# A change to a kernel

A Trainium2 kernel in raw Bass. Each change is traced through the code before it is run; then its result is given, and at the end why.

## The inputs

The reference program's inputs, by name, type and shape:

~~~text
x: float32 [4, 512, 512]
ctx_1024: float32 [4, 512, 256]
L0_xattn_Wq: float32 [512, 512]
L0_xattn_bq: float32 [512]
L0_xattn_Wk: float32 [256, 512]
L0_xattn_bk: float32 [512]
L0_xattn_Wv: float32 [256, 512]
L0_xattn_bv: float32 [512]
L0_xattn_Wkv_dca: float32 [256, 1024]
L0_xattn_bkv_dca: float32 [1024]
L0_xattn_qn_w: float32 [32]
L0_xattn_qn_b: float32 [32]
L0_xattn_kn_w: float32 [32]
L0_xattn_kn_b: float32 [32]
L0_xattn_kn_dca_w: float32 [32]
L0_xattn_kn_dca_b: float32 [32]
L0_xattn_Wo: float32 [512, 512]
L0_xattn_bo: float32 [512]
L0_ffn_Wr: float32 [512, 7]
L0_ffn_br: float32 [7]
L0_ffn_gate_bias: float32 [7]
L0_ffn_Wup: float32 [7, 512, 512]
L0_ffn_bup: float32 [7, 512]
L0_ffn_Wgate: float32 [7, 512, 512]
L0_ffn_bgate: float32 [7, 512]
L0_ffn_Wdown: float32 [7, 512, 512]
L0_ffn_bdown: float32 [7, 512]
L0_ffn_Wsu: float32 [512, 512]
L0_ffn_bsu: float32 [512]
L0_ffn_Wsg: float32 [512, 512]
L0_ffn_bsg: float32 [512]
L0_ffn_Wsd: float32 [512, 512]
L0_ffn_bsd: float32 [512]
~~~

## The kernel

This version passes the check below. Parts that the changes do not touch are left out, as marked.

~~~python
from contextlib import ExitStack
import numpy as np
import concourse.bass as bass
from concourse import mybir
F32 = mybir.dt.float32
F16 = mybir.dt.float16
BF16 = mybir.dt.bfloat16
I32 = mybir.dt.int32
U32 = mybir.dt.uint32
ALU = mybir.AluOpType
ACT = mybir.ActivationFunctionType
AX = mybir.AxisListType
ds = bass.ds
P = 128
B = 4
S = 512
D = 512
C = 256
H = 16
HD = D // H
NDCA = 16
NMAIN = S - NDCA
TB = S // P
NT = B * TB
KD = D // P
KC = C // P
CH = D // P
E = 7
NM = 3
TOP = 2
NBLK = (B * S * TOP + E * (P - 1)) // P
NSLOT = NBLK * P
NFIRST = 8
# ... lines 34 to 43 left out
SLOTS = HEAD_GROUP
MAX_EARLY = 2
# ... lines 46 to 51 stand in the diff
        return
    eng.wait_ge(sem, value)
class Map:
    def __init__(self, nc, base, limit):
        self.nc, self.at, self.limit = nc, base, limit
    def __call__(self, name, shape, dt):
        size = int(np.prod(shape[1:])) * (2 if dt in (F16, BF16) else 4)
        t = self.nc.alloc_sbuf_tensor_at(name, shape, dt, offset=self.at)
        self.at += -(-size // 32) * 32
        assert self.at <= self.limit, (name, self.at, self.limit)
        return t
def build(nc, t, out, upto=99, dbg=None):
    ctx = ExitStack()
    mine = []
    def sem(name):
        mine.append(nc.alloc_semaphore(name=name))
        return mine[-1]
# ... lines 69 to 72 left out
    def dram(name, shape, dt):
        return nc.dram_tensor(name, shape, dt, kind="Internal").ap()
    with ctx:
# ... lines 76 to 89 stand in the diff
        O_BYTES = B * KD * 2 * S * 2
        CONST = 2848 + 256 + 2 * HD * 4 + 2 * 32
        const = Map(nc, SBUF_HI - CONST, SBUF_HI)
# ... lines 93 to 97 left out
        slot = const("slot", [P, TOP, NT], I32)
        prob = const("prob", [P, TOP, NT], F32)
        pmat = const("pmat", [P, NT, 3, E + 1], F32)
        blk_k = const("blk_k", [P, NBLK], I32)
        blk_w = const("blk_w", [P, NBLK], I32)
        ws_tile = const("ws_tile", [P, 1], F32)
# ... lines 104 to 109 stand in the diff
        wo = nc.alloc_sbuf_tensor_at("wo", [P, 2, KD, D], F16, offset=WO_AT)
        V_AT = (WO_AT - V_BYTES) // 32 * 32
        v_all = nc.alloc_sbuf_tensor_at("v_all", [P, VSEG, B * H, HD], F32, offset=V_AT)
        O_AT = V_AT - O_BYTES
        oT_all = nc.alloc_sbuf_tensor_at("oT_all", [P, B, KD, 2, S], F16, offset=O_AT)
        zero = nc.alloc_sbuf_tensor_at("zero", [P, D], F32, offset=O_AT + (B - 1) * KD * 2 * S * 2)
        half_sb = Map(nc, SBUF_LO, V_AT)
        q_st = half_sb("q_st", [P, 2, 2, CH, PAIR * P], F16)
        k_st = half_sb("k_st", [P, 2, 2, CH, PAIR * P], F16)
        HALVES_AT = half_sb.at
        STK_AT = SBUF_LO + E_EARLY * PER_E
        stk_sb = Map(nc, STK_AT, STK_AT + 2 * SLOTS * S * 2)
        q_stk = stk_sb("q_stk", [P, SLOTS, S], F16)
        k_stk = stk_sb("k_stk", [P, SLOTS, S], F16)
        A_RAW_AT = stk_sb.at
        a_raw = nc.alloc_sbuf_tensor_at("a_raw", [P, 2, D], F32, offset=A_RAW_AT)
        late_heads = Map(nc, O_AT + (B - 1) * KD * 2 * S * 2 + 2 * S * 2, O_AT + O_BYTES)
        q_hi = late_heads("q_hi", [P, 2, S], F16)
        k_hi = late_heads("k_hi", [P, 2, S], F16)
        nm = nc.alloc_sbuf_tensor_at("nm", [P, TB, HEAD_GROUP, HD], BF16, offset=O_AT - P * TB * 2)
# ... lines 130 to 132 left out
        qk_stored = [[sem(f"{x}_stored{k}") for k in range(2)] for x in "qk"]
        x0_loaded = sem("x0_loaded")
# ... lines 135 to 140 stand in the diff
        seen_max = sem("a_max")
        xs_zeroed = sem("xs_zeroed")
# ... lines 143 to 149 left out
        def split_half(pool, raw, loaded, arrived, k, half, m, n, piece):
            x = (k % E if isinstance(k, int) else k) * 2 + half
            hi, lo = (w_exp[:, ds(x, 1), m, y, :, :].rearrange("p o k n -> p (o k n)") for y in range(2))
# ... lines 153 to 164 left out
        def scale_half(act, raw, loaded, arrived, k, half, m, n, piece):
            hi = w_exp[:, k % E * 2 + half, m, 0, :, :]
# ... lines 167 to 186 left out
def project(nc, t, sem, g_):
    ident, ident_b, ones, v_all, m_main, m_dca, wo = (
        g_[k] for k in ("ident", "ident_b", "ones", "v_all", "m_main", "m_dca", "wo"))
    q_dram, k_dram = g_["q_dram"], g_["k_dram"]
    sb = Map(nc, g_["HALVES_AT"], g_["V_AT"])
# ... lines 192 to 195 left out
    wq = sb("wq", [P, 2, KD, D], F16)
    assert sb.at == g_["STK_AT"]
    sb = Map(nc, g_["STK_AT"] + 2 * SLOTS * S * 2, g_["V_AT"])
    wkv = sb("wkv", [P, 2, KC, 2 * D], F16)
    wdca = sb("wdca", [P, 2, KC, 2 * D], F16)
# ... lines 201 to 206 left out
    x_in = sb("x_in", [P, 2, D], F32)
# ... lines 208 to 215 left out
    xT = sb("xT", [P, 2, 2, KD, P], F16)
    cT = sb("cT", [P, 2, 2, KC, P], F16)
    cTm = sb("cTm", [P, 2, KC, P], F16)
    cTd = sb("cTd", [P, 2, KC, P], F16)
# ... lines 220 to 226 left out
    assert sb.at <= g_["O_AT"] - P * TB * 2
    sb = Map(nc, g_["O_AT"], g_["O_AT"] + 3 * KD * 2 * S * 2)
# ... lines 229 to 233 left out
    names = """consts masks sel wq_ld wkv_ld wdca_ld b_loaded a_loaded w_sum b_sum wq_cent w_cent bq_cent b_cent w_16 wq_hi w_hi wq_lo wkv_lo w_lo aff_t aff
        stats aggr veps sd_r rs_r xn_r xT_t cT_t xT_h cT_h xT_l cT_l q_mm k_mm v_mm q_ev k_ev v_ev
        sq_r hv_s hv_r hs_r hr_r qn_r kn_r wo_ld wo_hi wo_16 wo_lo qT_t kT_t qa_r ka_r q_h k_h q_l k_l"""
    s = {n: sem("p_" + n) for n in names.split()}
    x_ld = [sem("p_x_loaded0"), sem("p_x_loaded1")]
    c_ld = [sem("p_c_loaded0"), sem("p_c_loaded1")]
    st_q, st_k = g_["qk_stored"]
    with ExitStack() as ps:
# ... lines 242 to 249 left out
        def load(sp, b, j):
            if isinstance(b, int):
                b, j = b + j // TB, j % TB
            else:
                b, j = (b + 1, j - TB) if j >= TB else (b, j)
            g = g_of(b, j)
            at_least(sp, s["xn_r"], g - 1)
            sp.dma_start(x_in[:, j % 2], t["x"][b, j * P:(j + 1) * P, :] if isinstance(b, int)
                         else t["x"].rearrange("b s d -> (b s) d")[ds(g * P, P), :]).then_inc(x_ld[j % 2], 16)
            at_least(sp, s["cT_t"], g - 1)
            sp.dma_start(c_in[:, j % 2], t["ctx_1024"].rearrange("b s d -> (b s) d")[ds(g * P, P), :]).then_inc(c_ld[j % 2], 16)
        def store(sp, b, j):
# ... lines 262 to 265 left out
            for buf, dst, hi, lo, done in ((q_st, q_dram, "q_h", "q_l", st_q), (k_st, k_dram, "k_h", "k_l", st_k)):
# ... lines 267 to 283 left out
        def first_heads(sp):
            for q in st_q + st_k:
                sp.wait_ge(q, 3 * 16 * (B - 1))
# ... lines 287 to 293 left out
        def _(sp):
# ... lines 295 to 305 left out
            for kv in range(2):
                dst = w_view(bkv[P - NDCA:P, 1, :], True)[:, :, kv, :]
                src = t["L0_xattn_bkv_dca"][kv * D:(kv + 1) * D].rearrange("(h d) -> h d", d=HD)
                sp.dma_start(dst, src.partition_broadcast(NDCA)).then_inc(s["b_loaded"], 16)
# ... lines 310 to 329 left out
        def _(pool):
# ... lines 331 to 358 left out
            for i in range(2):
# ... lines 360 to 364 left out
                while width:
                    pool.wait_ge(s["b_sum"], 6 * i + k)
                    dst = b_half[:, :, 0:width] if width > 1 else total.unsqueeze(2)
                    pool.tensor_tensor(dst, b_half[:, :, 0:width], b_half[:, :, width:2 * width], ALU.add).then_inc(s["b_sum"], 1)
# ... lines 369 to 409 left out
        def _(act):
# ... lines 411 to 413 left out
            def front(b, j):
# ... lines 415 to 417 left out
                act.activation(xT[:, j % 2, 0], psX.rearrange("p (k n) -> p k n", n=P), ACT.Copy).then_inc(s["xT_h"], 1)
# ... lines 419 to 499 left out
        def _(dve):
# ... lines 501 to 512 left out
            def front_a(b, j):
                g = g_of(b, j)
                dve.wait_ge(x_ld[j % 2], 16 * (b * (TB // 2) + j // 2 + 1))
                dve.bn_stats(st[:, j % 2], x_in[:, j % 2]).then_inc(s["stats"], 1)
# ... lines 517 to 529 left out
            def front_c(b, j):
                g = g_of(b, j)
                dve.wait_ge(s["xT_h"], g + 1)
                dve.tensor_tensor(xT[:, j % 2, 1], psX.rearrange("p (k n) -> p k n", n=P), xT[:, j % 2, 0],
                                  ALU.subtract).then_inc(s["xT_l"], 1)
# ... lines 535 to 652 left out
        def _(pe):
# ... lines 654 to 666 left out
            def product(dst, terms):
                for n, (a, w) in enumerate(terms):
                    ins = pe.matmul(dst, a, w, start=(n == 0), stop=(n == len(terms) - 1))
                return ins
            def passes(a, w, cols, chunks):
                return [(a[:, x, c, :], w[:, y, c, cols]) for c in range(chunks) for x, y in ((0, 0), (1, 0), (0, 1))]
            def mid(b, j):
                g = g_of(b, j)
                pe.wait_ge(s["xT_l"], g + 1)
# ... lines 676 to 682 left out
                else:
                    product(psQ, passes(xT[:, j % 2], wq, slice(0, D), KD)).then_inc(s["q_mm"], 1)
# ... lines 685 to 688 left out
                for dst, ev, mm, cols in ((psK, "k_ev", "k_mm", slice(0, D)), (psV, "v_ev", "v_mm", slice(D, 2 * D))):
# ... lines 690 to 694 left out
                    product(dst[:, :], terms).then_inc(s[mm], 1)
# ... lines 696 to 705 left out
            def early_scores(i):
# ... lines 707 to 711 left out
                for h in range(HEAD_GROUP):
                    at = slice(h * HD, (h + 1) * HD)
# ... lines 714 to 739 left out
def attend(nc, t, sem, g_):
    ident, ident_b, ones, v_all, oT_all, wo, q_stk, k_stk, q_hi, k_hi, nm, zero, loaded, hi_loaded = (
        g_[k] for k in "ident ident_b ones v_all oT_all wo q_stk k_stk q_hi k_hi nm zero stk_loaded hi_loaded".split())
# ... lines 743 to 752 left out
    sb = Map(nc, g_["A_RAW_AT"] + 2 * D * 4, g_["O_AT"] - P * TB * 2)
# ... lines 754 to 764 left out
    with ExitStack() as ps:
# ... lines 766 to 779 left out
        def _(sp):
# ... lines 781 to 785 left out
            for u in range(N):
# ... lines 787 to 801 left out
                if 0 <= n < NBLK:
                    sp.dma_start(g_["xs_dram"][n * P:(n + 1) * P, :], zero[:, :]).then_inc(g_["xs_zeroed"], 16)
# ... lines 804 to 807 left out
        def _(pool):
# ... lines 809 to 815 left out
            def load(n):
                m, k, half = early[n]
                g_["load_half"](pool, raw[:, :, :], raw_ld, k, half, m)
# ... lines 819 to 942 left out
        def _(pe):
            def scores(p, i):
# ... lines 945 to 947 left out
                for h in range(G):
                    at = slice(h * HD, (h + 1) * HD)
                    ins = pe.matmul(psS[:, h], q_hi[at, p % 2, i * P:(i + 1) * P], k_hi[at, p % 2, :], start=True, stop=True, tile_position=(h * HD, 0))
# ... lines 951 to 964 left out
            def four(dst, stationary, gr, moving, first, last):
                for j in range(G):
                    n = gr * G + j
                    ins = pe.matmul(dst[j * HD:(j + 1) * HD, :], stationary(n), moving(n), start=first, stop=last, tile_position=(0, j * HD))
# ... lines 969 to 1034 left out
def output(nc, t, sem, g_):
    w_exp, ident, oT_all, wo, slot, prob, pmat, blk_k, blk_w, b_up, b_gate = (
        g_[k] for k in "w_exp ident oT_all wo slot prob pmat blk_k blk_w b_up b_gate".split())
    low = Map(nc, SBUF_LO + E_EARLY * g_["PER_E"], g_["O_AT"])
    xn2 = low("xn2", [P, NT, D], F32)
    XT_AT = low.at
    xT_all = low("xT_all", [P, B, KD, 2, S], F16)
# ... lines 1042 to 1054 left out
    oh = [low(f"oh{k}", R, F32) for k in range(TOP)]
    top = low("top", [P, NT], F32)
    sel = low("sel_l", [P, TOP, NT], F32)
    mx = low("r_mx", [P, NT], F32)
    ex = low("r_ex", [P, TOP, NT], F32)
    den = low("r_den", [P, NT], F32)
    ph16 = low("ph16", [P, NT, E + 1], F16)
# ... lines 1062 to 1066 left out
    slot_f = low("slot_f", [P, TOP, NT], F32)
# ... lines 1068 to 1070 left out
    mid = Map(nc, g_["O_AT"], g_["V_AT"])
    XT = KD * 2 * S * 2
    again = [Map(nc, XT_AT + b * XT, XT_AT + (b + 1) * XT) for b in range(3)]
    u = [mid("f_u0", [P, KD, S], F32), again[0]("f_u1", [P, KD, S], F32)]
# ... lines 1075 to 1081 stand in the diff
    x1 = sb("o_x1", [P, 3, D], F32)
    x1_again = sb("o_x1_again", [P, 3, D], F32)
# ... lines 1084 to 1091 left out
    names = """r_loaded bo_copied br_loaded col_loaded xb_r x1_r stats aggr veps sd_r rs_r xn_r nT_t nT_c r_mm logit
        xT_h xT_l u_mm u_r u_h u_l g_mm silu g_r g_h g_l d_mm d_r
        const0 const1 iota member prefix exp_in exp slots probs"""
    s = {n: sem("o_" + n) for n in names.split()}
# ... lines 1096 to 1107 stand in the diff
        return x.unsqueeze(2).broadcast_to(R)
    with ExitStack() as ps:
# ... lines 1110 to 1116 left out
        def nth_chunk(kind, grp, c):
            return KD * ORDER.index((kind, grp)) + c
        def chunk_bank(kind, grp, c):
            return ring[nth_chunk(kind, grp, c) % len(ring)]
        @block.sync
        def _(sp):
            x_rows = t["x"].rearrange("b s d -> (b s) d")
            def load(n):
                at_least(sp, s["x1_r"], n - 2)
                sp.dma_start(x_in[:, n % 3], x_rows[n * P:(n + 1) * P, :]).then_inc(x_ld[n % 3], 16)
            load(1)
            load(2)
# ... lines 1129 to 1133 left out
            for n in range(NT + 1):
# ... lines 1135 to 1137 left out
                if n + 3 < NT:
                    load(n + 3)
            def again(m):
                sp.wait_ge(x1_st[m % 3], 16 * (m // 3 + 1))
                at_least(sp, s["d_r"], m - 2)
# ... lines 1143 to 1163 stand in the diff
            pool.memset(ones[:, :], 1.0).then_inc(s["const1"], 1)
            pool.iota(ramp_i[:, :], pattern=[[-1, E]], base=E, channel_multiplier=0).then_inc(s["iota"], 1)
# ... lines 1166 to 1169 left out
            for n in range(1, NT):
                if n == 1:
                    pool.wait_ge(s["bo_copied"], 1)
                pool.wait_ge(x_ld[n % 3], 16 * (n // 3 + (n % 3 > 0)))
                pool.tensor_tensor(x_in[:, n % 3], x_in[:, n % 3], bo[:, :], ALU.add).then_inc(s["xb_r"], 1)
# ... lines 1175 to 1177 left out
            for k in range(TOP):
                for n in range(NT):
                    place = NT * k + n
                    landed = scattered[place % IN_FLIGHT]
                    at_least(pool, landed, 16 * (place // IN_FLIGHT))
                    pool.indirect_dma_start(g_["xs_dram"], bass.IndirectOffsetOnAxis(ap=slot[:, k, n:n + 1], axis=0),
                                            xn2[:, n, :], None).then_inc(landed, 16)
            for landed in scattered:
                pool.wait_ge(landed, 16 * TOP * NT // IN_FLIGHT)
        @block.scalar
        def _(act):
# ... lines 1189 to 1191 left out
            def turned(n):
# ... lines 1193 to 1195 left out
                act.activation(xT_all[:, n // TB, :, 0, n % TB * P:(n % TB + 1) * P], psN[n % 2][:, :].rearrange("p (k n) -> p k n", n=P),
                               ACT.Copy).then_inc(s["xT_h"], 1)
            for n in range(NT + 2):
                if n >= 2:
                    turned(n - 2)
                if n < NT:
                    act.wait_ge(s["veps"], n + 1)
# ... lines 1203 to 1210 stand in the diff
            def gate(grp, c):
                act.wait_ge(s["g_mm"], KD * grp + c + 1)
                at_least(act, s["g_l"], KD * (grp - 1) + c + 1)
                act.activation(g[:, c, :], chunk_bank("g", grp, c)[:, :], ACT.Silu, scale=1.0 / WS, bias=b_gate[:, c:c + 1]).then_inc(s["silu"], 1)
            def gated_hi(grp, c):
                act.wait_ge(s["g_r"], KD * grp + c + 1)
                act.activation(gT[grp][:, c, 0, :], g[:, c, :], ACT.Copy).then_inc(s["g_h"], 1)
            act.wait_ge(s["col_loaded"], 32)
            for c in range(KD):
                up(0, c)
            for c in range(KD):
                up(1, c)
            act.wait_ge(s["exp_in"], 1)
            act.activation(ex[:, :, :], sel[:, :, :], ACT.Exp).then_inc(s["exp"], 1)
            for grp in range(2):
                for c in range(KD):
                    gate(grp, c)
# ... lines 1228 to 1233 stand in the diff
            def link(ins):
                n_links[0] += 1
# ... lines 1236 to 1243 left out
            def residual(n):
# ... lines 1245 to 1247 left out
                dve.scalar_tensor_tensor(x1[:, n % 3], psY[n % 2][:, :], 1.0 / WS, x_in[:, n % 3] if n else g_["a_raw"][:, 0, :],
# ... lines 1249 to 1256 left out
            def turned_low(n):
                dve.wait_ge(s["xT_h"], n + 1)
                at = slice(n % TB * P, (n % TB + 1) * P)
                dve.tensor_tensor(xT_all[:, n // TB, :, 1, at], psN[n % 2][:, :].rearrange("p (k n) -> p k n", n=P),
                                  xT_all[:, n // TB, :, 0, at], ALU.subtract).then_inc(s["xT_l"], 1)
# ... lines 1262 to 1273 left out
            def up_low(grp, c):
                dve.wait_ge(s["u_h"], KD * grp + c + 1)
                dve.tensor_tensor(uT[grp][:, c, 1, :], u[grp][:, c, :], uT[grp][:, c, 0, :], ALU.subtract).then_inc(s["u_l"], 1)
            def gated(grp, c):
                dve.wait_ge(s["silu"], KD * grp + c + 1)
                dve.tensor_tensor(g[:, c, :], g[:, c, :], u[grp][:, c, :], ALU.mult).then_inc(s["g_r"], 1)
# ... lines 1280 to 1282 left out
            def down(grp, j):
# ... lines 1284 to 1286 left out
                at_least(dve, y_st[m % 2], 16 * (m // 2))
                dve.scalar_tensor_tensor(y[:, m % 2], chunk_bank("d", grp, j)[:, :], 1.0 / WS, x1_again[:, m % 3], ALU.mult, ALU.add).then_inc(s["d_r"], 1)
# ... lines 1289 to 1296 left out
            up_low(0, 0)
# ... lines 1298 to 1303 left out
            up_low(0, 1)
            choose(1)
            dve.tensor_tensor(member[:, :, :], oh[0][:, :, :], oh[1][:, :, :], ALU.add).then_inc(s["member"], 1)
            up_low(0, 2)
            up_low(0, 3)
# ... lines 1309 to 1311 left out
            src, dst = tile_n, scan_a
            step = 1
            while step < NT:
                link(dve.tensor_copy(dst[:, 0:step, :], src[:, 0:step, :]))
                link(dve.tensor_tensor(dst[:, step:NT, :], src[:, step:NT, :], src[:, 0:NT - step, :], ALU.add))
                src, dst = dst, (scan_b if dst is scan_a else scan_a)
# ... lines 1318 to 1335 left out
            for k in range(TOP):
# ... lines 1337 to 1339 left out
            up_low(1, 0)
            for k in range(TOP):
# ... lines 1342 to 1344 left out
            for k in range(TOP):
                link(dve.tensor_tensor(sel[:, k, :], sel[:, k, :], mx[:, :], ALU.subtract))
            dve.tensor_copy(den[:, :], mx[:, :]).then_inc(s["exp_in"], 1)
            up_low(1, 1)
            up_low(1, 2)
            up_low(1, 3)
# ... lines 1351 to 1366 left out
            for k in range(TOP):
# ... lines 1368 to 1377 left out
            link(dve.tensor_copy(ph16[:, :, :], pmat[:, :, 1, :]))
# ... lines 1379 to 1384 stand in the diff
                down(1, j)
        @block.tensor
        def _(pe):
            def turn(n):
                pe.wait_ge(s["xn_r"], n + 1)
                at_least(pe, s["nT_c"], n - 1)
                at_least(pe, s["xT_l"], n - 1)
# ... lines 1392 to 1409 left out
            def free(kind, grp, c):
                q = nth_chunk(kind, grp, c)
                before = q - len(ring)
                if before >= 0:
                    what, of = ORDER[before // KD]
                    pe.wait_ge(s[{"u": "u_r", "g": "silu", "d": "d_r"}[what]], KD * of + before % KD + 1)
                elif q >= 4:
                    pe.wait_ge(s["nT_c"], NT)
                    pe.wait_ge(s["xT_l"], NT)
                elif q >= 2:
                    pe.wait_ge(s["x1_r"], NT)
            def weight(m, y, q):
                return w_exp[:, q // 2, m, y, q % 2, :]
            def product(dst, terms):
                for i, (a, b) in enumerate(terms):
                    ins = pe.matmul(dst[:, :], a, b, start=(i == 0), stop=(i == len(terms) - 1))
# ... lines 1426 to 1434 stand in the diff
                pe.wait_ge(s["u_l"], KD * grp + KD)
                at = slice(c * P, (c + 1) * P)
                product(chunk_bank("g", grp, c), [(weight(1, y, q)[:, at], uT[grp][:, q, x, :]) for q in range(KD)
                                                  for x, y in ((0, 0), (1, 0), (0, 1))]).then_inc(s["g_mm"], 1)
            def down(grp, j):
                free("d", grp, j)
                pe.wait_ge(s["g_l"], KD * grp + KD)
                at = slice(j * P, (j + 1) * P)
                product(chunk_bank("d", grp, j), [(gT[grp][:, q, x, at], weight(2, y, q)) for q in range(KD)
# ... lines 1444 to 1457 left out
            up(0, 0)
            scores(NT - 2)
            turn(NT - 1)
            up(0, 1)
            scores(NT - 1)
            up(0, 2)
            up(0, 3)
            prefix()
            for c in range(KD):
                up(1, c)
            for c in range(KD):
# ... lines 1469 to 1474 stand in the diff
                down(1, j)
def routed(nc, t, sem, g_):
    w_exp, blk_k, blk_w, ident, seen, ws_tile, bias = (
        g_[k] for k in "w_exp blk_k blk_w ident seen ws_tile bias".split())
# ... lines 1479 to 1495 stand in the diff
    def live(n, lag):
# ... lines 1497 to 1510 left out
    with ExitStack() as ps:
# ... lines 1512 to 1517 left out
        def _(sp):
            def rows(name, n):
                return g_[name][ds(n * P, P), :]
            def load(n, j):
                at_least(sp, s["xT_t"], n - 1)
                sp.dma_start(x_in[:, j], rows("xs_dram", n)).then_inc(x_ld[j], 16)
# ... lines 1524 to 1528 left out
            def step(n, j, i):
                if not isinstance(n, int) or n + 2 < N:
                    load(n + 2, j)
                if live(n, -1):
                    biases(n + 1)
                if live(n, 2):
                    sp.wait_ge(s["y_r"], n - 1)
# ... lines 1536 to 1546 stand in the diff
            sp.wait_ge(late_ld, 32)
        @block.gpsimd
        def _(pool):
            def load(k, half, m):
                g_["load_half"](pool, raw[:, half], raw_ld[half], k, half, m)
            def halves(k, last):
                for m in range(NM):
                    for half in range(2):
# ... lines 1555 to 1558 left out
                            continue
                        pool.wait_ge(g_["split_done"], n + 2)
# ... lines 1561 to 1566 stand in the diff
                halves(k, False)
            halves(E - 1, False)
            halves(E, False)
            pool.wait_ge(s["y_mm"], B * S // P)
            halves(E + 1, True)
        @block.scalar
        def _(act):
            def hi_part(dst, src):
                return act.activation(dst, src[:, :].rearrange("p (k n) -> p k n", n=P), ACT.Copy)
            def step(n, j, i):
# ... lines 1577 to 1580 left out
                if live(n, 0):
                    act.wait_ge(s["uT_t"], n + 1)
                    at_least(act, s["g_mm"], n)
                    hi_part(uT[:, 0], psUT).then_inc(s["uT_h"], 1)
                if live(n, 2):
                    act.wait_ge(s["y_mm"], n - 1)
                    at_least(act, y_st[j], 16 * (i - 1))
                    act.activation(y[:, j], psY[:, :], ACT.Copy, scale=1.0 / WS).then_inc(s["y_r"], 1)
                if live(n, -1):
                    act.wait_ge(s["xT_t"], n + 2)
                    at_least(act, s["u_mm"], n)
                    hi_part(xT[:, (j + 1) % 2, 0], psX).then_inc(s["xT_h"], 1)
# ... lines 1593 to 1598 stand in the diff
        def _(dve):
            def lo_part(pair, src):
                return dve.tensor_tensor(pair[:, 1], src[:, :].rearrange("p (k n) -> p k n", n=P), pair[:, 0], ALU.subtract)
            def biased(dst, src, m, done, n):
                return dve.scalar_tensor_tensor(dst, src[:, :], 1.0 / WS, bias[:, m, :], ALU.mult, ALU.add).then_inc(done, 1)
            def step(n, j, i):
                if live(n, 0):
                    dve.wait_ge(s["u_mm"], n + 1)
                    dve.wait_ge(s["b_up"], (n + 1) * 16)
                    at_least(dve, s["g_r"], n - 1)
# ... lines 1609 to 1613 left out
                if live(n, 0):
                    dve.wait_ge(s["uT_h"], n + 1)
                    lo_part(uT, psUT).then_inc(s["uT_l"], 1)
                if live(n, -1):
                    dve.wait_ge(s["xT_h"], n + 2)
                    lo_part(xT[:, (j + 1) % 2], psX).then_inc(s["xT_l"], 1)
                if live(n, 0):
                    dve.wait_ge(s["g_mm"], n + 1)
                    dve.wait_ge(s["b_gate"], (n + 1) * 16)
                    at_least(dve, s["gT_t"], n)
# ... lines 1624 to 1629 stand in the diff
        def _(pe):
            def transposes(dst, src, done):
                for c in range(KD):
                    ins = pe.transpose(dst[:, c * P:(c + 1) * P], src[:, c * P:(c + 1) * P], ident[:, :])
                ins.then_inc(done, 1)
            def product(dst, a, w, m, chunks=range(KD)):
                terms = []
                for c in chunks:
                    for x, part in ((0, 0), (1, 0), (0, 1)):
                        terms.append((a[:, x, c, :], w_exp[:, ds(w * 2 + c // 2, 1), m, part, c % 2, :].rearrange("p o n -> p (o n)")))
                for k, (stationary, moving) in enumerate(terms):
                    ins = pe.matmul(dst[:, :], stationary, moving, start=(k == 0 and chunks[0] == 0),
                                    stop=(k == len(terms) - 1 and chunks[-1] == KD - 1))
                return ins
# ... lines 1644 to 1647 left out
            def step(n, j, i):
                if live(n, 0):
                    k, w = turn(n), place(n)
                    pe.wait_ge(g_["split_done"], k * (2 * NM) + 2 * NM + 1)
                    pe.wait_ge(s["xT_l"], n + 1)
                    at_least(pe, s["u_r"], n)
                    product(psU, xT[:, j], w, 0).then_inc(s["u_mm"], 1)
                if live(n, 2):
# ... lines 1656 to 1658 left out
                    product(psY, gT[:, j], w2, 2, range(0, KD // 2))
                if live(n, 1):
                    pe.wait_ge(s["g_r"], n)
# ... lines 1662 to 1667 left out
                if live(n, 2):
                    product(psY, gT[:, j], w2, 2, range(KD // 2, KD)).then_inc(s["y_mm"], 1)
                if live(n, -1):
                    pe.wait_ge(x_ld[(j + 1) % 2], (i + 1 if j == 0 else i + 2) * 16)
                    at_least(pe, s["xT_l"], n + 1)
                    transposes(psX, x_in[:, (j + 1) % 2], s["xT_t"])
                if live(n, 0):
                    pe.wait_ge(s["uT_l"], n + 1)
                    at_least(pe, s["g_in"], n)
                    product(psG, uT, w, 1).then_inc(s["g_mm"], 1)
            step(-1, 1, -1)
            run(pe, step)
            pe.wait_ge(late_ld, 32)
            pe.wait_ge(g_["split_done"], (E + 1) * (2 * NM) + 2 * NM + 1)
            pe.wait_ge(s["xT_l"], N)
            pe.wait_ge(s["u_r"], N)
# ... lines 1684 to 1690 stand in the diff
    w_exp, slot, prob, pmat, ident, xT, of, b_up, b_gate = (
        g_[k] for k in "w_exp slot prob pmat ident xT_late of_first b_up b_gate".split())
    GRP = (NT - NFIRST) // TB
    K3 = 3 * (E + 1)
    low = Map(nc, SBUF_LO, SBUF_LO + g_["PER_E"])
    yr0 = low("l_yr0", [P, 6, TOP, D], F32)
    sb = Map(nc, g_["LATE_AT"], g_["WO_AT"] + 2 * KD * D * 2)
    yr1 = sb("l_yr1", [P, NT - 6, TOP, D], F32)
    of_more = sb("l_of", [P, NT - NBASE, D], F32)
    u = sb("l_u", [P, GRP, KD, S], F32)
    uT = sb("l_uT", [P, GRP, KD, 2, S], F16)
    g = sb("l_g", [P, KD, S], F32)
    gT = sb("l_gT", [P, GRP, KD, 2, S], F16)
    bd_raw = sb("bd_raw", [K3, D], F32)
    bd_16 = sb("bd_16", [K3, D], F32)
    bd_hi = sb("bd_hi", [K3, D], F16)
    bd = sb("bd", [P, D], F16)
    low3 = sb("low3", [K3, 1], F32)
    pT = sb("pT", [P, NT, P], F16)
    names = """u_r u_h u_l g_mm silu g_r g_h g_l d_mm d_r
        d_loaded low3 zero3 bd0 bd1 pT_t pT_c acc0 acc1 p_mm p_r stored"""
    s = {n: sem("l_" + n) for n in names.split()}
# ... lines 1713 to 1719 stand in the diff
        return of[:, m, :] if m < NBASE else of_more[:, m - NBASE, :]
    with ExitStack() as ps:
# ... lines 1722 to 1726 left out
        def nth_chunk(kind, grp, c):
            return KD * ORDER.index((kind, grp)) + c
        def chunk_bank(kind, grp, c):
            return ring[nth_chunk(kind, grp, c) % len(ring)]
        def rows_of(dr, m):
# ... lines 1732 to 1737 stand in the diff
            out_rows = out.rearrange("b s d -> (b s) d")
            def store(m):
                if m < NFIRST:
                    sp.wait_ge(s["p_r"], m + 1)
                else:
                    sp.wait_ge(s["d_r"], m - NFIRST + 1)
# ... lines 1744 to 1746 left out
            for j in range(TB):
                store(TB + j)
                store(NFIRST + j)
            for j in range(TB):
                store(NFIRST + TB + j)
            sp.wait_ge(s["stored"], 16 * NT)
        @block.gpsimd
        def _(pool):
            pool.memset(low3[:, :], -1.0).then_inc(s["low3"], 1)
            pool.wait_ge(s["low3"], 1)
# ... lines 1757 to 1764 stand in the diff
                                            bass.IndirectOffsetOnAxis(ap=slot[:, k, m:m + 1], axis=0)).then_inc(ready[m % len(ready)], 16)
        @block.scalar
        def _(act):
# ... lines 1768 to 1771 left out
            def up(grp, c):
                act.wait_ge(s["u_mm"], KD * grp + c + 1)
                act.activation(u[:, grp, c, :], chunk_bank("u", grp, c)[:, :], ACT.Identity, scale=1.0 / WS, bias=b_up[:, c:c + 1]).then_inc(s["u_r"], 1)
                act.wait_ge(s["u_r"], KD * grp + c + 1)
                act.activation(uT[:, grp, c, 0, :], u[:, grp, c, :], ACT.Copy).then_inc(s["u_h"], 1)
            def gate(grp, c):
                act.wait_ge(s["g_mm"], KD * grp + c + 1)
                at_least(act, s["g_l"], KD * (grp - 1) + c + 1)
                act.activation(g[:, c, :], chunk_bank("g", grp, c)[:, :], ACT.Silu, scale=1.0 / WS, bias=b_gate[:, c:c + 1]).then_inc(s["silu"], 1)
            def gated_hi(grp, c):
                act.wait_ge(s["g_r"], KD * grp + c + 1)
                act.activation(gT[:, grp, c, 0, :], g[:, c, :], ACT.Copy).then_inc(s["g_h"], 1)
            def turned_probs(q):
                act.wait_ge(s["pT_t"], q + 1)
                if q == 0:
                    act.wait_ge(s["zero3"], 2)
                act.activation(pT[0:K3, 4 * q:4 * q + 4, :].rearrange("p n t -> p (n t)"), psP[q % 2][0:K3, :], ACT.Copy).then_inc(s["pT_c"], 1)
            up(0, 0)
            up(0, 1)
            up(0, 2)
# ... lines 1792 to 1809 stand in the diff
        @block.vector
        def _(dve):
            def up_low(grp, c):
                dve.wait_ge(s["u_h"], KD * grp + c + 1)
                dve.tensor_tensor(uT[:, grp, c, 1, :], u[:, grp, c, :], uT[:, grp, c, 0, :], ALU.subtract).then_inc(s["u_l"], 1)
            def gated(grp, c):
                dve.wait_ge(s["silu"], KD * grp + c + 1)
                dve.tensor_tensor(g[:, c, :], g[:, c, :], u[:, grp, c, :], ALU.mult).then_inc(s["g_r"], 1)
# ... lines 1818 to 1820 left out
            def gathered(m):
                dve.wait_ge(ready[m % len(ready)], 16 * TOP * (m // len(ready) + 1))
                if m >= NBASE:
                    dve.wait_ge(base_ld[m // NBASE - 1], 16)
                for k, done in enumerate(("acc0", "acc1")):
                    dve.scalar_tensor_tensor(row(m), yr(m, k), prob[:, k, m:m + 1], row(m), ALU.mult, ALU.add).then_inc(s[done], 1)
                    dve.wait_ge(s[done], m + 1)
# ... lines 1828 to 1832 left out
            def down(grp, j):
                dve.wait_ge(s["d_mm"], TB * grp + j + 1)
                total(NFIRST + TB * grp + j, chunk_bank("d", grp, j), s["d_r"])
            dve.memset(bd[:, :], 0.0).then_inc(s["zero3"], 1)
            dve.memset(pT[:, :, :], 0.0).then_inc(s["zero3"], 1)
            for c in range(KD):
                up_low(0, c)
            dve.wait_ge(s["bd0"], 2)
            dve.wait_ge(s["low3"], 2)
# ... lines 1842 to 1861 stand in the diff
                down(0, j)
            for j in range(TB):
                gathered(NFIRST + TB + j)
                down(1, j)
        @block.tensor
        def _(pe):
            def free(kind, grp, c):
                before = nth_chunk(kind, grp, c) - len(ring)
                if before >= 0:
                    what, of_grp = ORDER[before // KD]
                    pe.wait_ge(s[{"u": "u_r", "g": "silu", "d": "d_r"}[what]], KD * of_grp + before % KD + 1)
            def weight(m, y, q):
                return w_exp[:, 2 + q // 2, m, y, q % 2, :]
            def product(dst, terms):
                for i, (a, b) in enumerate(terms):
                    ins = pe.matmul(dst[:, :], a, b, start=(i == 0), stop=(i == len(terms) - 1))
                return ins
# ... lines 1879 to 1889 stand in the diff
            def down(grp, j):
                free("d", grp, j)
                pe.wait_ge(s["g_l"], KD * grp + KD)
                at = slice(j * P, (j + 1) * P)
                product(chunk_bank("d", grp, j), [(pT[:, NFIRST + TB * grp + j, :], bd[:, :])] + [
                    (gT[:, grp, q, x, at], weight(2, y, q)) for q in range(KD)
                    for x, y in ((0, 0), (1, 0), (0, 1))]).then_inc(s["d_mm"], 1)
            def turn_probs(q):
                at_least(pe, s["pT_c"], q - 1)
                for c in range(4):
                    ins = pe.transpose(psP[q % 2][0:K3, c * P:(c + 1) * P], pmat[:, 4 * q + c, :, :].rearrange("p a e -> p (a e)"), ident[:, :])
                ins.then_inc(s["pT_t"], 1)
            def first_bias(m):
                if m == 0:
                    pe.wait_ge(s["pT_c"], NT // 4)
                    pe.wait_ge(s["bd1"], 1)
# ... lines 1906 to 1924 stand in the diff
                if c:
                    first_bias(c + 1)
            for j in range(TB):
                down(0, j)
                if j + TB + 1 < NFIRST:
# ... lines 1930 to 1932 left out
def kernel(**inputs):
# ... lines 1934 to 1939 left out
    out = nc.dram_tensor("out_0_dram", (B, S, D), F32, kind="ExternalOutput").ap()
# ... lines 1941 to 1943 left out
~~~

## The check

Each version is built for the chip and then run in the instruction-level simulator with its race detector on. The run must end, and the outputs must be finite and agree with the reference within bounds. A version can fail by a data race, a semaphore race, a deadlock, NaN or inf, wrong values, a read of memory that it has not written, or a refusal by the build. The simulator fills memory that was never written with NaN and refuses most reads of bytes that still belong to an earlier tile.

## Change 1, to the kernel above

~~~diff
--- before.py
+++ after.py
@@ -46,6 +46,7 @@
 UP_EARLY = 2
 Y_EARLY = 2
 IN_FLIGHT = 4
+GATHERED = 8
 SBUF_LO, SBUF_HI = 16512, 229344
 def at_least(eng, sem, value):
     if isinstance(value, int) and value <= 0:
@@ -76,14 +77,16 @@
         q_dram = dram("q_dram", (3, B * D, S), F16)
         k_dram = dram("k_dram", (3, B * D, S), F16)
         x1_dram = dram("x1_dram", (B * S, D), F32)
-        xT_dram = dram("xT_dram", (P, B // 2 * KD * 2 * S), F16)
+        xT_dram = dram("xT_dram", (P, KD * 2 * S), F16)
+        u_dram = dram("u_dram", (P, KD * S), F32)
+        uT_dram = dram("uT_dram", (P, KD * 2 * S), F16)
         xs_dram = dram("xs_dram", (NSLOT, D), F32)
         ys_dram = dram("ys_dram", (NSLOT, D), F32)
         W_BYTES = E * NM * 2 * KD * D * 2
         PER_E = W_BYTES // E
         w_exp = nc.alloc_sbuf_tensor_at("w_exp", [P, 2 * E, NM, 2, KD // 2, D], F16, offset=SBUF_LO)
         late_sb = Map(nc, SBUF_LO + 2 * PER_E, SBUF_LO + 3 * PER_E)
-        xT_late = late_sb("xT_late", [P, B // 2, KD, 2, S], F16)
+        xT_late = late_sb("xT_late", [P, KD, 2, S], F16)
         of_first = late_sb("of_first", [P, NBASE, D], F32)
         LATE_AT = late_sb.at
         V_BYTES = B * H * VSEG * HD * 4
@@ -104,6 +107,7 @@
         seen = const("seen", [P, 1], F32)
         b_up = const("b_up", [P, KD], F32)
         b_gate = const("b_gate", [P, KD], F32)
+        x_rows = nc.alloc_sbuf_tensor_at("x_rows", [P, 2, D], F32, offset=SBUF_LO + E * PER_E + 20480)
         AUX_AT = SBUF_HI - CONST - 4096
         bias = nc.alloc_sbuf_tensor_at("bias", [P, 2, D], F32, offset=AUX_AT)
         WO_AT = SBUF_HI - CONST - 2 * KD * D * 2
@@ -135,6 +139,9 @@
         bo_loaded = sem("bo_loaded")
         stk_loaded = [sem(f"stack_loaded{n}") for n in range(SLOTS)]
         hi_loaded = [sem(f"hi_loaded{n}") for n in range(2)]
+        x_ld = [sem("e_x_loaded0"), sem("e_x_loaded1")]
+        u_stored = sem("u_stored")
+        first_stored = [sem("o_y_stored0"), sem("o_y_stored1")]
         s_mm = sem("a_s_mm")
         late_u_mm = sem("l_u_mm")
         y_mm = sem("o_y_mm")
@@ -1075,7 +1082,9 @@
     uT = [mid("f_uT0", [P, KD, 2, S], F16), again[2]("f_uT1", [P, KD, 2, S], F16)]
     g = mid("f_g", [P, KD, S], F32)
     gT = [mid("f_gT0", [P, KD, 2, S], F16), again[1]("f_gT1", [P, KD, 2, S], F16)]
-    sb = Map(nc, g_["V_AT"], g_["WO_AT"])
+    u.append(u[0])
+    uT.append(uT[0])
+    sb = Map(nc, g_["V_AT"], SBUF_LO + E * g_["PER_E"] + 20480)
     wr = sb("wr", [P, KD, E], F32)
     bo = sb("bo", [P, D], F32)
     x_in = sb("o_x", [P, 3, D], F32)
@@ -1096,12 +1105,13 @@
     s["y_mm"] = g_["y_mm"]
     x_ld = [sem(f"o_x_loaded{k}") for k in range(3)]
     x1_st = [sem(f"o_x1_stored{k}") for k in range(3)]
-    xT_st = [sem("o_xT_stored0"), sem("o_xT_stored1")]
+    xT_st = sem("o_xT_stored")
     again_ld = [sem(f"o_x1_again_loaded{k}") for k in range(3)]
-    y_st = [sem("o_y_stored0"), sem("o_y_stored1")]
+    y_st, first_rows, x_rows_ld = g_["first_stored"], g_["x_rows"], g_["x_ld"]
     dve_step = sem("o_dve_step")
     scattered = [sem(f"o_scattered{k}") for k in range(IN_FLIGHT)]
-    ORDER = (("u", 0), ("u", 1), ("g", 0), ("g", 1), ("d", 0), ("d", 1))
+    ORDER = (("u", 0), ("u", 1), ("g", 0), ("g", 1), ("u", 2), ("d", 0), ("d", 1))
+    BATCH = (0, 1, B - 1)
     def over_tiles(x):
         return x.unsqueeze(1).broadcast_to(R)
     def over_experts(x):
@@ -1143,21 +1153,25 @@
                 sp.dma_start(x1_again[:, m % 3], g_["x1_dram"][m * P:(m + 1) * P, :]).then_inc(again_ld[m % 3], 16)
             for m in range(3):
                 again(m)
-            for b in range(B // 2, B):
-                sp.wait_ge(s["xT_l"], TB * (b + 1))
-                sp.dma_start(g_["xT_dram"][:, (b - B // 2) * KD * 2 * S:(b - B // 2 + 1) * KD * 2 * S],
-                             xT_all[:, b, :, :, :].rearrange("p k x s -> p (k x s)")).then_inc(xT_st[b - B // 2], 16)
+            sp.wait_ge(s["xT_l"], TB * (B // 2 + 1))
+            sp.dma_start(g_["xT_dram"], xT_all[:, B // 2, :, :, :].rearrange("p k x s -> p (k x s)")).then_inc(xT_st, 16)
+            for c in range(KD):
+                sp.wait_ge(s["u_l"], 2 * KD + c + 1)
+                sp.dma_start(g_["u_dram"][:, c * S:(c + 1) * S], u[2][:, c, :]).then_inc(g_["u_stored"], 16)
+                sp.dma_start(g_["uT_dram"][:, c * 2 * S:(c + 1) * 2 * S], uT[2][:, c, :, :].rearrange("p x s -> p (x s)")).then_inc(g_["u_stored"], 16)
             for m in range(NFIRST):
+                if m == TB + 1:
+                    for landed in scattered:
+                        sp.wait_ge(landed, 16 * TOP * NT // IN_FLIGHT)
+                    for n in range(2):
+                        sp.dma_start(first_rows[:, n], g_["xs_dram"][n * P:(n + 1) * P, :]).then_inc(x_rows_ld[n], 16)
                 sp.wait_ge(s["d_r"], m + 1)
                 sp.dma_start(g_["x1_dram"][m * P:(m + 1) * P, :], y[:, m % 2]).then_inc(y_st[m % 2], 16)
                 if m + 3 < NFIRST:
                     again(m + 3)
             for k in range(3):
                 sp.wait_ge(x1_st[k], 16 * ((NT - 1 - k) // 3 + 1))
-            for q in xT_st:
-                sp.wait_ge(q, 16)
-            for q in y_st:
-                sp.wait_ge(q, 8 * NFIRST)
+            sp.wait_ge(xT_st, 16)
         @block.gpsimd
         def _(pool):
             pool.memset(tri[:, :], 1.0).then_inc(s["const0"], 1)
@@ -1203,8 +1217,11 @@
                     act.activation(sd[:, n % 2], ve[:, n % 2], ACT.Sqrt).then_inc(s["sd_r"], 1)
             def up(grp, c):
                 act.wait_ge(s["u_mm"], KD * grp + c + 1)
-                if grp and c == 0:
-                    act.wait_ge(xT_st[0], 16)
+                if grp == 1 and c == 0:
+                    act.wait_ge(xT_st, 16)
+                if grp == 2 and c == 0:
+                    act.wait_ge(s["g_r"], KD)
+                    act.wait_ge(s["g_mm"], KD)
                 act.activation(u[grp][:, c, :], chunk_bank("u", grp, c)[:, :], ACT.Identity, scale=1.0 / WS, bias=b_up[:, c:c + 1]).then_inc(s["u_r"], 1)
                 act.wait_ge(s["u_r"], KD * grp + c + 1)
                 act.activation(uT[grp][:, c, 0, :], u[grp][:, c, :], ACT.Copy).then_inc(s["u_h"], 1)
@@ -1228,6 +1245,8 @@
                     if c:
                         gated_hi(grp, c - 1)
                 gated_hi(grp, KD - 1)
+            for c in range(KD):
+                up(2, c)
         @block.vector
         def _(dve):
             n_links = [0]
@@ -1379,6 +1398,8 @@
             link(dve.tensor_copy(pmat[:, :, 0, :], ph16[:, :, :]))
             link(dve.tensor_copy(pmat[:, :, 2, :], ph16[:, :, :]))
             link(dve.tensor_tensor(pmat[:, :, 1, :], pmat[:, :, 1, :], ph16[:, :, :], ALU.subtract))
+            for c in range(KD):
+                up_low(2, c)
             for j in range(TB):
                 down(0, j)
             for j in range(TB):
@@ -1426,9 +1447,9 @@
                 return ins
             def up(grp, c):
                 free("u", grp, c)
-                pe.wait_ge(s["xT_l"], TB * grp + TB)
+                pe.wait_ge(s["xT_l"], TB * (BATCH[grp] + 1))
                 at = slice(c * P, (c + 1) * P)
-                product(chunk_bank("u", grp, c), [(weight(0, y, q)[:, at], xT_all[:, grp, q, x, :]) for q in range(KD)
+                product(chunk_bank("u", grp, c), [(weight(0, y, q)[:, at], xT_all[:, BATCH[grp], q, x, :]) for q in range(KD)
                                                   for x, y in ((0, 0), (1, 0), (0, 1))]).then_inc(s["u_mm"], 1)
             def gate(grp, c):
                 free("g", grp, c)
@@ -1469,6 +1490,8 @@
                 gate(0, c)
             for c in range(KD):
                 gate(1, c)
+            for c in range(KD):
+                up(2, c)
             for j in range(TB):
                 down(0, j)
             for j in range(TB):
@@ -1479,17 +1502,18 @@
     tag = "e_"
     N = NBLK
     sb = Map(nc, SBUF_LO + E * g_["PER_E"], g_["AUX_AT"])
-    x_in = sb(tag + "x", [P, 2, D], F32)
+    x_in, x_ld, first_stored = g_["x_rows"], g_["x_ld"], g_["first_stored"]
     xT = sb(tag + "xT", [P, 2, 2, KD, P], F16)
     u = sb(tag + "u", [P, 2, D], F32)
     uT = sb(tag + "uT", [P, 2, KD, P], F16)
     g = sb(tag + "g", [P, D], F32)
     gT = sb(tag + "gT", [P, 2, 2, KD, P], F16)
     y = sb(tag + "y", [P, 2, D], F32)
+    assert sb.at == SBUF_LO + E * g_["PER_E"] + 20480
+    sb.at += 2 * D * 4
     raw = sb("e_raw", [P, 2, 2, D], F32)
     names = "xT_t xT_h xT_l u_mm u_r uT_t uT_h uT_l g_mm g_in silu g_r gT_t gT_h gT_l y_mm y_r b_up b_gate"
     s = {n: sem(tag + n) for n in names.split()}
-    x_ld = [sem(tag + "x_loaded0"), sem(tag + "x_loaded1")]
     raw_ld = [sem("e_raw_loaded0"), sem("e_raw_loaded1")]
     late_ld = sem("e_late_loaded")
     y_st = [sem(tag + "y_stored0"), sem(tag + "y_stored1")]
@@ -1536,11 +1560,11 @@
                     sp.dma_start(rows("ys_dram", n - 2), y[:, j]).then_inc(y_st[j], 16)
                 if isinstance(n, int) and n == N - 2:
                     sp.wait_ge(s["y_mm"], 2 * (B * S // P))
-                    sp.dma_start(g_["xT_late"][:, :, :, :, :].rearrange("p b k x s -> p (b k x s)"), g_["xT_dram"]).then_inc(late_ld, 16)
+                    sp.dma_start(g_["xT_late"][:, :, :, :].rearrange("p k x s -> p (k x s)"), g_["xT_dram"]).then_inc(late_ld, 16)
+                    for q in first_stored:
+                        sp.wait_ge(q, 8 * NFIRST)
                     sp.dma_start(g_["of_first"][:, :, :], g_["x1_dram"][0:NBASE * P, :].rearrange("(n p) d -> p n d", p=P)).then_inc(late_ld, 16)
-            load(0, 0)
             biases(0)
-            load(1, 1)
             run(sp, step)
             for q in y_st:
                 sp.wait_ge(q, 8 * N)
@@ -1561,6 +1585,7 @@
                         if not isinstance(k, int):
                             pool.tensor_tensor(seen[:, :], ws_tile[:, :], ws_tile[:, :], ALU.add)
                         load(*((k, half, m + 1) if m < NM - 1 else (k + 1, half, 0)))
+            pool.wait_ge(g_["u_stored"], 16 * 2 * KD)
             for half in range(2):
                 load(E_EARLY, half, 0)
             with pool.Fori(E_EARLY, E - 1) as k:
@@ -1593,6 +1618,8 @@
                 if live(n, 0):
                     act.wait_ge(s["g_in"], n + 1)
                     act.activation(g[:, :], g[:, :], ACT.Silu).then_inc(s["silu"], 1)
+            for q in first_stored:
+                act.wait_ge(q, 8 * NFIRST)
             step(-1, 1, -1)
             run(act, step)
         @block.vector
@@ -1624,6 +1651,8 @@
                     biased(g[:, :], psG, 1, s["g_in"], n)
                     dve.wait_ge(s["silu"], n + 1)
                     dve.tensor_tensor(g[:, :], g[:, :], u[:, j], ALU.mult).then_inc(s["g_r"], 1)
+            for q in first_stored:
+                dve.wait_ge(q, 8 * NFIRST)
             step(-1, 1, -1)
             run(dve, step)
         @block.tensor
@@ -1684,7 +1713,7 @@
             for c, dst in enumerate((psX, psU)[:UP_EARLY]):
                 terms = [(q, x, y) for q in range(KD) for x, y in ((0, 0), (1, 0), (0, 1))]
                 for i, (q, x, y) in enumerate(terms):
-                    ins = pe.matmul(dst[:, :], w_exp[:, 2 + q // 2, 0, y, q % 2, c * P:(c + 1) * P], g_["xT_late"][:, 0, q, x, :],
+                    ins = pe.matmul(dst[:, :], w_exp[:, 2 + q // 2, 0, y, q % 2, c * P:(c + 1) * P], g_["xT_late"][:, q, x, :],
                                     start=(i == 0), stop=(i == len(terms) - 1))
                 ins.then_inc(g_["late_u_mm"], 1)
 def late(nc, t, sem, g_, out):
@@ -1713,7 +1742,8 @@
     s["u_mm"] = g_["late_u_mm"]
     ready = [sem(f"l_gathered{m}") for m in range(NT // 2)]
     base_ld = [sem(f"l_base_loaded{q}") for q in range(NT // NBASE - 1)]
-    ORDER = (("u", 0), ("u", 1), ("g", 0), ("g", 1), ("d", 0), ("d", 1))
+    u_ld, uT_ld = sem("l_u_loaded"), sem("l_uT_loaded")
+    ORDER = (("u", 0), ("g", 0), ("g", 1), ("d", 0), ("d", 1))
     def yr(m, k):
         return yr0[:, m, k, :] if m < 6 else yr1[:, m - 6, k, :]
     def row(m):
@@ -1732,6 +1762,8 @@
             return dr[m * P:(m + 1) * P, :]
         @block.sync
         def _(sp):
+            sp.dma_start(uT[:, 1].rearrange("p k x s -> p (k x s)"), g_["uT_dram"]).then_inc(uT_ld, 16)
+            sp.dma_start(u[:, 1].rearrange("p k s -> p (k s)"), g_["u_dram"]).then_inc(u_ld, 16)
             for q in range(1, NT // NBASE):
                 sp.dma_start(of_more[:, (q - 1) * NBASE:q * NBASE, :],
                              g_["x1_dram"][q * NBASE * P:(q + 1) * NBASE * P, :].rearrange("(n p) d -> p n d", p=P)).then_inc(base_ld[q - 1], 16)
@@ -1757,8 +1789,8 @@
             pool.affine_select(out=low3[:, :], in_=low3[:, :], compare_op=ALU.is_ge, fill=0.0, base=-2 * (E + 1),
                                pattern=[[0, 1]], channel_multiplier=1).then_inc(s["low3"], 1)
             for m in range(NT):
-                if m >= IN_FLIGHT // TOP:
-                    before = m - IN_FLIGHT // TOP
+                if m >= GATHERED // TOP:
+                    before = m - GATHERED // TOP
                     pool.wait_ge(ready[before % len(ready)], 16 * TOP * (before // len(ready) + 1))
                 for k in range(TOP):
                     pool.indirect_dma_start(yr(m, k), None, g_["ys_dram"],
@@ -1792,18 +1824,14 @@
             act.wait_ge(s["d_loaded"], 16 * 6)
             act.activation(bd_hi[:, :], bd_raw[:, :], ACT.Copy, scale=WS).then_inc(s["bd0"], 1)
             act.activation(bd_16[:, :], bd_raw[:, :], ACT.Copy, scale=WS).then_inc(s["bd0"], 1)
+            turned_probs(0)
             up(0, 3)
-            turned_probs(0)
             turned_probs(1)
-            up(1, 0)
-            up(1, 1)
-            turned_probs(2)
-            turned_probs(3)
-            up(1, 2)
-            up(1, 3)
             for grp in range(GRP):
                 for c in range(KD):
                     gate(grp, c)
+                    if grp == 0 and c < 2:
+                        turned_probs(2 + c)
                     if c:
                         gated_hi(grp, c - 1)
                 gated_hi(grp, KD - 1)
@@ -1842,20 +1870,22 @@
             dve.wait_ge(s["zero3"], 2)
             dve.scalar_tensor_tensor(bd[0:K3, :], bd_hi[:, :], low3[:, :], bd_16[:, :], ALU.mult, ALU.add).then_inc(s["bd1"], 1)
             for c in range(KD):
-                up_low(1, c)
-                gathered(c)
-            for c in range(KD):
                 gated(0, c)
                 if c:
                     gated_low(0, c - 1)
-                gathered(TB + c)
+                gathered(c)
             gated_low(0, KD - 1)
+            dve.wait_ge(u_ld, 16)
             for c in range(KD):
                 gated(1, c)
                 if c:
                     gated_low(1, c - 1)
                 first_total(c)
+                if c % 2:
+                    gathered(TB + c // 2)
             gated_low(1, KD - 1)
+            for m in range(TB + TB // 2, NFIRST):
+                gathered(m)
             for j in range(TB):
                 gathered(NFIRST + j)
                 first_total(TB + j)
@@ -1879,11 +1909,14 @@
             def up(grp, c):
                 free("u", grp, c)
                 at = slice(c * P, (c + 1) * P)
-                product(chunk_bank("u", grp, c), [(weight(0, y, q)[:, at], xT[:, grp, q, x, :]) for q in range(KD)
+                product(chunk_bank("u", grp, c), [(weight(0, y, q)[:, at], xT[:, q, x, :]) for q in range(KD)
                                                   for x, y in ((0, 0), (1, 0), (0, 1))]).then_inc(s["u_mm"], 1)
             def gate(grp, c):
                 free("g", grp, c)
-                pe.wait_ge(s["u_l"], KD * grp + KD)
+                if grp == 0:
+                    pe.wait_ge(s["u_l"], KD)
+                else:
+                    pe.wait_ge(uT_ld, 16)
                 at = slice(c * P, (c + 1) * P)
                 product(chunk_bank("g", grp, c), [(weight(1, y, q)[:, at], uT[:, grp, q, x, :]) for q in range(KD)
                                                   for x, y in ((0, 0), (1, 0), (0, 1))]).then_inc(s["g_mm"], 1)
@@ -1906,19 +1939,16 @@
                 at_least(pe, s["p_r"], m - 1)
                 pe.matmul(psP[m % 2][:, :], pT[:, m, :], bd[:, :], start=True, stop=True).then_inc(s["p_mm"], 1)
             pe.wait_ge(g_["split_done"], (E + 1) * (2 * NM) + 2 * NM + 1)
-            for c in range(UP_EARLY, KD):
-                up(0, c)
+            assert UP_EARLY == 2
+            up(0, 2)
             turn_probs(0)
+            up(0, 3)
             turn_probs(1)
-            up(1, 0)
-            up(1, 1)
-            turn_probs(2)
-            turn_probs(3)
-            up(1, 2)
-            up(1, 3)
             for c in range(KD):
                 gate(0, c)
-                if c >= 2:
+                if c < 2:
+                    turn_probs(2 + c)
+                else:
                     first_bias(c - 2)
             for c in range(KD):
                 gate(1, c)
~~~

### Trace

1. Hunks in order.
 - GATHERED = 8 is added.
 - xT_dram and xT_late shrink to one batch; u_dram and uT_dram are new.
 - x_rows is a fixed SBUF tensor.
 - x_ld, u_stored and first_stored are made in build.
 - output: u[2]/uT[2] alias u[0]/uT[0]; the limit of `sb` is lowered; ORDER gains ("u", 2); BATCH is (0, 1, 3).
 - output SP stores batch 2's xT, then u and uT of batch 3, and preloads x_rows; its waits on y_st go.
 - output Act, DVE and PE gain up(2, c).
 - routed: x_in is x_rows, loads 0 and 1 go, and new waits stand on SP, Pool, Act and DVE.
 - late: u and uT of group 1 come from DRAM; the probability turns and gathers are reordered.

2. Space. PER_E = 3·2·4·512·2 = 24576, so E·PER_E = 172032 and w_exp ends at 16512 + 172032 = 188544. x_rows is 209024..213120. In routed, xT 4096 + u 4096 + uT 2048 + g 2048 + gT 4096 + y 4096 = 20480, so the assertion holds. After the 4096 skip, raw takes 213120..221312. CONST = 2848 + 256 + 256 + 64 = 3424, so AUX_AT = 229344 − 3424 − 4096 = 221824, and raw fits.

3. Does output's `sb` fit below 209024? Its printed tiles are wr 128 (padded), bo 2048, and o_x, o_x1, o_x1_again at 6144 each: 20608. VSEG, hence V_AT, is left out, and so is the place of output's y. The total cannot be formed; this stays an open risk of a refusal.

4. late_sb: xT_late is now 4·2·512·2 = 8192 bytes, half of before, so LATE_AT moves down 8192 and late gains room. late reads `w_exp[:, 2 + q // 2, ...]`, halves 2 and 3, which is slot 1; late_sb starts at slot 2. No overlap there.

5. up(2) and the aliases. Does Act overwrite u[0] or uT[0] while they are read? `act.wait_ge(s["g_r"], KD)` means all four gated(0, c) have read u[0]; `act.wait_ge(s["g_mm"], KD)` means gate(0, 0..3) has read uT[0], both halves. DVE's up_low(2, c) writes the low half after u_h 8 + c + 1, which follows those waits. Closed.

6. Operands of up(2). It reads `xT_all[:, BATCH[grp], ...]` = batch 3 after xT_l 4·4 = 16. The `again` maps reuse batches 0, 1 and 2 only (u1, gT1, uT1), so batch 3 is intact. uT1 overwrites batch 2, whose store is awaited by `act.wait_ge(xT_st, 16)` before up(1, 0). Closed.

7. Banks in output. Chunks now run u0 0–3, u1 4–7, g0 8–11, g1 12–15, u2 16–19, d0 20–23, d1 24–27. PE issues in that order, and `free` reads the same ORDER, waiting for u_r, silu or d_r of the actual former owner. For a former owner in u2, u_r 8 + c + 1 is reached by Act's up(2, c). The rule holds for any ring length.

8. Progress in output. SP issues again(0..2), the batch 2 store, then waits u_l 9..12. That needs PE up(2), Act up(2) and DVE up_low(2), all before any down. None of these waits for SP's later y stores. At m = 5 SP waits for `scattered`; Pool's scatters serve slots computed on DVE before the downs. again(7) was issued at m = 4, so no x1 row is withheld. No cycle.

9. DRAM handover. Eight DMAs give u_stored 8·16 = 128, and Pool waits `16 * 2 * KD` = 128 before it loads weights that lead to writes of w_exp over the old u and uT. u2 and uT2 lie in the first 16 KiB of `mid`, while the last 16 KiB below V_AT are g and gT0. The routed buffers start at 188544. Could these overlap a u store still in flight? The end of uT0 is V_AT − 16384, and V_AT is VSEG·8192 below WO_AT = 217728; VSEG is unseen, but at least one segment per key tile makes it 4 or more and V_AT at most 184960, which is clear of 188544.

10. x_rows. SP waits each of the four scatter semaphores to 16·2·16/4 = 128, then loads rows 0..255 of xs_dram, so all scatters have landed. The Trainium skill says only the full DMA increment means the data landed, and that is the count used. PE's routed wait on x_ld[0] of 16 is met by the preload. load(2, 0) waits xT_t ≥ 1 before overwriting slot 0. The semaphore thus never has two uncollected loads.

11. The removed y_st waits. Output's y may still be read by a store when routed begins. Act and DVE wait `8 * NFIRST` = 64 on each; four stores per semaphore give 64. PE writes PSUM; SP writes x_rows and bias, which lie above `sb`'s limit, and near its end xT_late and of_first in slot 2 of w_exp, which lies below `sb`; Pool's raw starts at 213120, above the limit too. Pool's writes to w_exp cannot be followed fully, as split_half's waits are left out. SP's read of x1_dram into of_first also waits both semaphores first, and SP's of_more reads follow it.

12. late, loads. SP loads uT[:, 1] and u[:, 1] with a semaphore each. PE's gate(1) waits uT_ld 16, DVE waits u_ld 16 before gated(1, 0). u_dram was ordered by Pool's wait; SP reads it in the next block, where it also issues of_more with no wait of its own. The order rests on the end of the block, whose code is not printed.

13. late, probability turns. PE: up 2, turn 0, up 3, turn 1, gate(0,0), turn 2, gate(0,1), turn 3. Act: up 2, turned 0, up 3, turned 1, gate(0,0), turned 2, gate(0,1), turned 3. The orders agree. turn 2 waits pT_c ≥ 1 for its bank. first_bias(0) follows gate(0,2) and waits pT_c 4 and bd1; DVE sends bd1 after up_low(0, 3), before gated(0, 0), so it arrives.

14. late, p_r. first_bias(2) follows gate(1,1) and needs p_r 1: first_total(0) follows gated(1,0), which needs g_mm 5, already issued. first_bias(3) needs p_r 2: gated(1,1), likewise issued. first_bias(4) after gate(1,3) needs p_r 3. first_bias(5) after down(0,0) needs p_r 4: first_total(3) after gated(1,3). first_bias(7) needs p_r 6: first_total(5) follows DVE's down(0,0), and PE has issued down(0,1) and down(0,2). No cycle.

15. late, gathers on DVE run 0,1,2,3, then 4 at c = 1, 5 at c = 3, then 6 and 7, then 8 onward: increasing, as `dve.wait_ge(s[done], m + 1)` needs. Each first_total(m) follows gathered(m). Pool now lets m − 4 gate m; `ready` has 8 entries, and m = 8 is issued after m = 4 waited for m = 0, so no semaphore carries two tiles at once.

16. late ORDER drops ("u", 1); chunks 0 and 1 remain the early ones counted by late_u_mm. u_l reaches 4, as gate(0) asks. Group 0 is batch 2 from xT_late and group 1 is batch 3 from DRAM, matching rows 8..11 and 12..15.

17. Weighing. No printed line breaks an order or count. The riskiest new access is u[2]/uT[2] over u[0]/uT[0], closed by the g_r and g_mm waits, with u_stored guarding the later reuse. What remains is the unseen space total of step 3 and, less, the unseen split waits. The forecast is a pass.

Verdict before the run: it passes the check (chance of passing: 72 in 100).

### Result

The version passed the check. It also gave the right result on a Trainium2 chip.

## Why change 1 passed

A near version deadlocked:

~~~text
DeadlockException: Deadlock detected!
simulate(): machine quiescent with 8 timeline(s) still parked — deadlock:
  Core 0: DVE waits for an instruction of its own.
  The program has branches, so an instruction said to be still to come may never run.
  Core 0: DVE is stuck at I-12146 (TensorScalarPtr, kernel.py:1854): l_acc0 (Sem238) is 8 and must be >= 9. DVE I-12154 (TensorScalarPtr, kernel.py:1854) would add 1, but comes 5 instructions after this wait, on the same engine; 7 more instructions would add to it.
[cut]
~~~

From that version to this one:

~~~diff
--- before.py
+++ after.py
@@ -1885,7 +1885,7 @@
                     gathered(TB + c // 2)
             gated_low(1, KD - 1)
+            for m in range(TB + TB // 2, NFIRST):
+                gathered(m)
             for j in range(TB):
-                if j < TB // 2:
-                    gathered(TB + TB // 2 + j)
                 gathered(NFIRST + j)
                 first_total(TB + j)
~~~

The place most easily broken is the order of `gathered` calls on DVE. `gathered(m)` adds one to `acc0`, then DVE itself runs `dve.wait_ge(s[done], m + 1)`. So DVE must issue the tiles as 0, 1, 2, …: with a gap, the increment that the wait needs sits behind the wait on the same engine. This rule comes from the code, and the message agrees.

The version issues 0–3 in the first gate loop, 4 and 5 at c = 1 and 3, then `for m in range(TB + TB // 2, NFIRST):` gives 6 and 7, and only then `gathered(NFIRST + j)` gives 8 onward.

The near version put `gathered(TB + TB // 2 + j)` inside the loop that runs `down(0, j)`, so its order there was 6, 8, 7, 9. After tiles 0–6 and tile 8, `acc0` is 8, while tile 8 waits for 9. The message says so: "l_acc0 (Sem238) is 8 and must be >= 9", and the next adder "comes 5 instructions after this wait, on the same engine". That adder is then tile 7's, and the "7 more" are tiles 9 to 15. The other parked timelines likely wait behind DVE. On a chip the same self-wait would hang by the code; not run.

The trace in hindsight. Step 15 decided it: it listed the gathers as increasing and tied that to `dve.wait_ge(s[done], m + 1)`, the exact line the near version trips over. Step 17 named the reuse of `u[0]`/`uT[0]` as riskiest instead; that access is closed as step 5 says. 

The result settles step 3's open doubt, the unseen space total, since the build took the kernel. Step 9 took VSEG, unseen, as at least 4. Step 11 left Pool's `w_exp` writes open behind left-out lines, and step 12 rested on an unprinted block end; the simulator met no race there.

To carry over. When calls that each end by waiting on a count tied to their index are moved between loops of one engine, write out the issue order and check that the count before each wait can reach index plus one.
